# A change to a kernel

A Trainium2 kernel in Tile. Each change is traced through the code before it is run; then its result is given, and at the end why.

## The inputs

From the reference program:

~~~python
kernel_name = 'mk_adj_preln_d1_adj_512_0e1a82'
def setup_inputs(seed: int = 0):
    np.random.seed(seed)
    _w = jnp.asarray
    def _rec_inputs():
        import jax
        import jax.numpy as jnp
        _gk = jax.random.key(seed)
        x = -1.394e-06 + 0.9999 * jax.random.normal(jax.random.fold_in(_gk, 1), (32, 512, 512), jnp.float32)
        _a = jax.random.bernoulli(jax.random.fold_in(_gk, 2), 0.0078125, (32, 512, 512))
        _a = jnp.logical_or(_a, jnp.swapaxes(_a, -1, -2))
        _a = jnp.logical_or(_a, jnp.eye(512, dtype=bool))
        adj = _a.astype(jnp.int32)
        return x, adj
    x, adj = _rec_inputs()
    def _L0_gnn_setup():
        import jax, jax.numpy as jnp
        import numpy as np
        NEG_INF = -1000000000.0
        NEG_SLOPE = 0.2
        def gat_layer(x, mask, W, a_src, a_dst, bias, concat):
            B, N, _ = x.shape
            H, F = a_src.shape
            xl = (x @ W).reshape(B, N, H, F)
            asrc = jnp.einsum('bnhf,hf->bnh', xl, a_src)
            adst = jnp.einsum('bnhf,hf->bnh', xl, a_dst)
            e = jax.nn.leaky_relu(asrc[:, :, None, :] + adst[:, None, :, :], NEG_SLOPE)
            e = jnp.where(mask[..., None], e, NEG_INF)
            attn = jax.nn.softmax(e, axis=1)
            out = jnp.einsum('bsdh,bshf->bdhf', attn, xl)
            if concat:
                out = out.reshape(B, N, H * F)
            else:
                out = out.mean(axis=2)
            return out + bias
        key = jax.random.key(seed)
        ks = jax.random.split(key, 10)
        B, N, Din, Fh, H, Dout = (8, 1024, 512, 256, 4, 512)
        s = 0.05
        return {'adj': jax.random.randint(ks[0], (B, N, N), 0, 2, dtype=jnp.int32), 'x': jax.random.normal(ks[1], (B, N, Din), dtype=jnp.float32), 'W1': jax.random.normal(ks[2], (Din, H * Fh), dtype=jnp.float32) * s, 'att_src1': jax.random.normal(ks[3], (H, Fh), dtype=jnp.float32) * s, 'att_dst1': jax.random.normal(ks[4], (H, Fh), dtype=jnp.float32) * s, 'b1': jax.random.normal(ks[5], (H * Fh,), dtype=jnp.float32) * s, 'W2': jax.random.normal(ks[6], (H * Fh, Dout), dtype=jnp.float32) * s, 'att_src2': jax.random.normal(ks[7], (1, Dout), dtype=jnp.float32) * s, 'att_dst2': jax.random.normal(ks[8], (1, Dout), dtype=jnp.float32) * s, 'b2': jax.random.normal(ks[9], (Dout,), dtype=jnp.float32) * s}
    _L0_gnn_all = _L0_gnn_setup()
    _L0_gnn_in = {k: v for k, v in _L0_gnn_all.items() if k in ('W1', 'att_src1', 'att_dst1', 'b1', 'W2', 'att_src2', 'att_dst2', 'b2', )}
    del _L0_gnn_all
    return {
        "x": x,
        "adj": adj,
        "L0_gnn_W1": _L0_gnn_in["W1"],
        "L0_gnn_att_src1": _L0_gnn_in["att_src1"],
        "L0_gnn_att_dst1": _L0_gnn_in["att_dst1"],
        "L0_gnn_b1": _L0_gnn_in["b1"],
        "L0_gnn_W2": _L0_gnn_in["W2"],
        "L0_gnn_att_src2": _L0_gnn_in["att_src2"],
        "L0_gnn_att_dst2": _L0_gnn_in["att_dst2"],
        "L0_gnn_b2": _L0_gnn_in["b2"],
    }
~~~

## The kernel

This version passes the check below.

~~~python
from contextlib import ExitStack
import concourse.bass as bass
import concourse.tile as tile
from concourse import mybir
from concourse._compat import with_exitstack
from concourse.masks import make_identity
F32 = mybir.dt.float32
BF16 = mybir.dt.bfloat16
I32 = mybir.dt.int32
AF = mybir.ActivationFunctionType
OP = mybir.AluOpType
PSUM = bass.MemoryType.PSUM
DRAM = bass.MemoryType.DRAM
P = 128
EPS = 1e-5
SLOPE = 0.2
BIG = 2.0**100
def rows_of(ap, n):
    return bass.AP(tensor=ap.tensor, offset=ap.offset, ap=[[0, n], [1, ap.shape[-1]]])
@with_exitstack
def tile_gat(
    ctx: ExitStack,
    tc: tile.TileContext,
    x: bass.AP,
    adj: bass.AP,
    w1: bass.AP,
    as1: bass.AP,
    ad1: bass.AP,
    b1: bass.AP,
    w2: bass.AP,
    as2: bass.AP,
    ad2: bass.AP,
    b2: bass.AP,
    out: bass.AP,
):
    nc = tc.nc
    B, N, D = x.shape
    H, FH = as1.shape
    HF = H * FH
    DO = w2.shape[1]
    NT = N // P
    KT = D // P
    FT = HF // P
    FPH = FH // P
    W = FH + 2
    assert N == 512 and D == 512 and DO == D and FH == 256 and H == 4
    const = ctx.enter_context(tc.tile_pool(name="const", bufs=1))
    work = ctx.enter_context(tc.tile_pool(name="work", bufs=2))
    psum = ctx.enter_context(tc.tile_pool(name="psum", bufs=1, space=PSUM))
    dram = ctx.enter_context(tc.tile_pool(name="dram", bufs=2, space=DRAM))
    identf = const.tile([P, P], F32, name="identf")
    make_identity(nc, identf)
    identb = const.tile([P, P], BF16, name="identb")
    nc.vector.tensor_copy(identb, identf)
    diag = const.tile([P, P], BF16, name="diag")
    nc.vector.tensor_scalar_mul(diag, identf, BIG)
    half = const.tile([P, NT], F32, name="half")
    nc.vector.memset(half, -0.5)
    w1_sb = const.tile([P, KT, H, W], F32, name="w1_sb")
    w2_sb = const.tile([P, FT, DO + 2], F32, name="w2_sb")
    b1_sb = const.tile([P, FT], F32, name="b1_sb")
    b2_sb = const.tile([P, DO], F32, name="b2_sb")
    xl = const.tile([P, NT, H, W + 1], F32, name="xl")
    nc.vector.memset(xl[:, :, :, W : W + 1], 1.0)
    xl2 = const.tile([P, NT, DO + 3], F32, name="xl2")
    nc.vector.memset(xl2[:, :, DO + 2 : DO + 3], 1.0)
    def weights():
        for k in range(KT):
            nc.sync.dma_start(
                w1_sb[:, k, :, 2:], w1[k * P : (k + 1) * P, :].rearrange("p (h f) -> p h f", h=H)
            )
        for a, v in enumerate((as1, ad1)):
            for h in range(H):
                bc = work.tile([P, FH], F32, tag="e2", name=f"a1_{a}_{h}", bufs=2)
                nc.sync.dma_start(bc, rows_of(v[h], P))
                for k in range(KT):
                    junk = work.tile([P, FH], F32, tag="et", name=f"j1_{a}_{h}_{k}", bufs=2)
                    nc.vector.scalar_tensor_tensor(
                        junk, w1_sb[:, k, h, 2:], 1.0, bc, op0=OP.mult, op1=OP.mult,
                        accum_out=w1_sb[:, k, h, a : a + 1],
                    )
        nc.sync.dma_start(w2_sb[:, :, 1 : DO + 1], w2.rearrange("(k p) f -> p k f", p=P))
        nc.sync.dma_start(b1_sb, b1.rearrange("(c p) -> p c", p=P))
        nc.sync.dma_start(b2_sb, rows_of(b2, P))
        for a, v in enumerate((as2, ad2)):
            bc = work.tile([P, DO], F32, tag="e2", name=f"a2_{a}", bufs=2)
            nc.sync.dma_start(bc, rows_of(v[0], P))
            at = a * (DO + 1)
            for k in range(FT):
                junk = work.tile([P, DO], F32, tag="et", name=f"j2_{a}_{k}", bufs=2)
                nc.vector.scalar_tensor_tensor(
                    junk, w2_sb[:, k, 1 : DO + 1], 1.0, bc, op0=OP.mult, op1=OP.mult,
                    accum_out=w2_sb[:, k, at : at + 1],
                )
    XT, ADJ, HT, MASK, MASKT = {}, {}, {}, {}, {}
    def load(b):
        XT[b], ADJ[b] = [], []
        for t in range(NT):
            xt = work.tile([P, D], F32, tag="x", name=f"x{b}_{t}", bufs=4)
            nc.sync.dma_start(xt, x[b, t * P : (t + 1) * P, :])
            XT[b].append(xt)
            a = work.tile([P, N], I32, tag="adj", name=f"adj{b}_{t}", bufs=2)
            nc.sync.dma_start(a, adj[b, t * P : (t + 1) * P, :])
            ADJ[b].append(a)
    def front(b):
        stats = work.tile([P, NT, nc.vector.BN_STATS_DIM], F32, tag="stats", name=f"stats{b}")
        mv = work.tile([P, NT, nc.vector.BN_AGGR_DIM], F32, tag="mv", name=f"mv{b}")
        for t in range(NT):
            nc.vector.bn_stats(stats[:, t, :], XT[b][t])
            nc.vector.bn_aggr(mv[:, t, :], stats[:, t, :])
        rstd = work.tile([P, NT], F32, tag="rstd", name=f"rstd{b}")
        nc.vector.tensor_scalar_add(rstd, mv[:, :, 1], EPS)
        nc.gpsimd.tensor_tensor(rstd, rstd, half, op=OP.pow)
        yield
        HT[b] = work.tile([P, KT, N], F32, tag="ht", name=f"ht{b}", bufs=2)
        for t in range(NT):
            hn = work.tile([P, D], F32, tag="hn", name=f"hn{b}_{t}")
            nc.vector.tensor_scalar(
                hn, XT[b][t], mv[:, t, 0:1], rstd[:, t : t + 1], op0=OP.subtract, op1=OP.mult
            )
            ps = psum.tile([P, KT, P], F32, tag="tp", name=f"pht{b}_{t}", bufs=3)
            for k in range(KT):
                nc.tensor.transpose(ps[:, k, :], hn[:, k * P : (k + 1) * P], identf)
            nc.scalar.activation(HT[b][:, :, t * P : (t + 1) * P], ps, AF.Relu)
            yield
        del XT[b]
        m = work.tile([P, NT, N], BF16, tag="m", name=f"m{b}", bufs=3)
        for t, a in enumerate(ADJ.pop(b)):
            nc.vector.tensor_scalar(m[:, t, :], a, 0.0, BIG, op0=OP.is_gt, op1=OP.mult)
        blocks = bass.AP(tensor=m.tensor, offset=m.offset, ap=[m.ap[0], [N + P, NT], [1, P]])
        nc.vector.tensor_max(blocks, blocks, diag[:, None, :].to_broadcast([P, NT, P]))
        MASK[b] = m
        yield
        MASKT[b] = work.tile([P, NT, N], BF16, tag="mt", name=f"mt{b}", bufs=2)
        for d in range(NT):
            ps = psum.tile([P, N], BF16, tag="tp", name=f"pm{b}_{d}", bufs=3)
            for t in range(NT):
                nc.tensor.transpose(
                    ps[:, t * P : (t + 1) * P], m[:, t, d * P : (d + 1) * P], identb
                )
            nc.vector.tensor_scalar_add(MASKT[b][:, d, :], ps, -BIG)
            yield
    def soft(b, layer, n, cols, give):
        name = f"{b}_{layer}"
        sc = work.tile([P, 2, n, NT], F32, tag=f"sc{layer}", name=f"sc{name}")
        cols(sc)
        sa2 = work.tile([P, n, NT], F32, tag=f"sa2{layer}", name=f"sa2{name}")
        nc.vector.tensor_scalar_mul(sa2, sc[:, 0], SLOPE)
        q = n * NT
        def spread(v, rows, per, tag, bufs):
            k = rows * NT
            ps = psum.tile([k, P], F32, tag="sc", name=f"p{tag}{name}", bufs=1)
            nc.tensor.transpose(ps, v, identf)
            sb = work.tile([k, P], F32, tag=f"r{tag}", name=f"r{tag}{name}")
            nc.vector.tensor_copy(sb, ps)
            dr = dram.tile([k, P], F32, tag=f"d{tag}", name=f"d{tag}{name}")
            nc.sync.dma_start(dr, sb)
            got = []
            for i in range(0, rows, per):
                o = work.tile([P, per, N], F32, tag=f"o{tag}", name=f"o{tag}{name}_{i}", bufs=bufs)
                nc.sync.dma_start(
                    o.rearrange("p r n -> p (r n)"),
                    bass.AP(tensor=dr.tensor, offset=dr.offset + i * N, ap=[[0, P], [1, per * N]]),
                )
                got.append(o)
            return got
        asr = spread(sc[:, 0].rearrange("p h t -> p (h t)"), n, n, "as", 1)[0]
        yield
        mx = work.tile([P, n, NT], F32, tag=f"mx{layer}", name=f"mx{name}")
        for h in range(n):
            for d in range(NT):
                junk = work.tile([P, N], BF16, tag="junk", name=f"junk{name}_{h}_{d}", bufs=1)
                nc.vector.tensor_tensor_reduce(
                    out=junk, in0=asr[:, h, :], in1=MASKT[b][:, d, :], scale=1.0, scalar=-BIG,
                    op0=OP.add, op1=OP.max, accum_out=mx[:, h, d : d + 1],
                )
                if d % 2:
                    yield
        if layer == 2:
            del MASKT[b]
        ad = sc[:, 1]
        top = work.tile([P, n, NT], F32, tag=f"top{layer}", name=f"top{name}")
        nc.vector.tensor_add(top, mx, ad)
        nc.vector.scalar_tensor_tensor(top, top, SLOPE, top, op0=OP.mult, op1=OP.max)
        r = work.tile([P, n, 2, NT], F32, tag=f"r{layer}", name=f"r{name}")
        nc.vector.tensor_sub(r[:, :, 0, :], ad, top)
        nc.vector.scalar_tensor_tensor(r[:, :, 1, :], ad, SLOPE, top, op0=OP.mult, op1=OP.subtract)
        rr = spread(r.rearrange("p h i t -> p (h i t)"), 2 * n, 2, "rr", 2)
        yield
        for h in range(n):
            p = work.tile([P, NT, N], F32, tag="p", name=f"p{name}_{h}", bufs=4)
            for t in range(0, NT, 2):
                e2 = work.tile([P, 2, N], F32, tag="e2", name=f"e2{name}_{h}_{t}", bufs=2)
                for j in range(2):
                    nc.scalar.activation(
                        p[:, t + j, :], rr[h][:, 0, :], AF.Exp, bias=sc[:, 0, h, t + j : t + j + 1]
                    )
                    nc.scalar.activation(
                        e2[:, j, :], rr[h][:, 1, :], AF.Exp, bias=sa2[:, h, t + j : t + j + 1]
                    )
                pp = p[:, t : t + 2, :]
                nc.vector.tensor_max(pp, pp, e2)
                nc.vector.tensor_tensor(pp, pp, MASK[b][:, t : t + 2, :], op=OP.min)
                yield
            give(h, p)
        if layer == 2:
            del MASK[b]
    PS1, PS2, H1 = {}, {}, {}
    def project1(b):
        ht = HT.pop(b)
        for t in range(NT):
            for hp in range(0, H, 2):
                ps = psum.tile([P, 2, 512], F32, tag="mm", name=f"pxl{b}_{t}_{hp}", bufs=2)
                for j in range(2):
                    for k in range(KT):
                        nc.tensor.matmul(
                            ps[:, j, :W], ht[:, k, t * P : (t + 1) * P], w1_sb[:, k, hp + j, :],
                            start=(k == 0), stop=(k == KT - 1),
                        )
                nc.scalar.activation(xl[:, t, hp : hp + 2, :W], ps[:, :, :W], AF.Copy)
                yield
    def cols1(sc):
        nc.vector.tensor_copy(sc, xl[:, :, :, 0:2].rearrange("p t h c -> p c h t"))
    def turn(b, h, z):
        for f in range(FPH):
            g = h * FPH + f
            ps = psum.tile([P, N], F32, tag="tp", name=f"pz{b}_{g}", bufs=3)
            for d in range(NT):
                nc.tensor.transpose(
                    ps[:, d * P : (d + 1) * P], z[:, d, f * P : (f + 1) * P], identf
                )
            bias = b1_sb[:, g : g + 1]
            e = work.tile([P, N], F32, tag="et", name=f"e{b}_{g}", bufs=2)
            nc.scalar.activation(e, ps, AF.Exp, bias=bias)
            nc.vector.tensor_scalar(e, e, 1.0, -1.0, op0=OP.min, op1=OP.add)
            nc.vector.scalar_tensor_tensor(H1[b][:, g, :], ps, bias, e, op0=OP.add, op1=OP.max)
            yield
    def gather1(b):
        H1[b] = work.tile([P, FT, N], F32, tag="h1", name=f"h1{b}", bufs=1)
        turns = []
        for h in range(H):
            p = PS1.pop((b, h))
            z = work.tile([P, NT, FH], F32, tag="z", name=f"z{b}_{h}")
            for dp in range(0, NT, 2):
                ps = psum.tile([P, 2, 512], F32, tag="mm", name=f"po{b}_{h}_{dp}", bufs=2)
                for j in range(2):
                    d = dp + j
                    for s in range(NT):
                        nc.tensor.matmul(
                            ps[:, j, : FH + 1], p[:, s, d * P : (d + 1) * P], xl[:, s, h, 2 : W + 1],
                            start=(s == 0), stop=(s == NT - 1),
                        )
                inv = work.tile([P, 2, 1], F32, tag="inv", name=f"inv{b}_{h}_{dp}", bufs=4)
                nc.vector.reciprocal(inv, ps[:, :, FH : FH + 1])
                nc.scalar.activation(z[:, dp, :], ps[:, 0, :FH], AF.Copy, scale=inv[:, 0, :])
                nc.vector.tensor_scalar_mul(z[:, dp + 1, :], ps[:, 1, :FH], inv[:, 1, :])
                if turns:
                    next(turns[0], None)
                yield
            turns = [turn(b, h, z)]
        for _ in turns[0]:
            pass
        yield
    def project2(b):
        h1 = H1.pop(b)
        for t in range(NT):
            ps = psum.tile([P, 2, 512], F32, tag="mm", name=f"pxm{b}_{t}", bufs=2)
            for k in range(FT):
                for j in range(2):
                    nc.tensor.matmul(
                        ps[:, j, : W - 1], h1[:, k, t * P : (t + 1) * P],
                        w2_sb[:, k, j * (W - 1) : (j + 1) * (W - 1)],
                        start=(k == 0), stop=(k == FT - 1),
                    )
            nc.scalar.activation(
                xl2[:, t, : DO + 2].rearrange("p (c w) -> p c w", c=2), ps[:, :, : W - 1], AF.Copy
            )
            yield
    def cols2(sc):
        nc.vector.tensor_copy(sc[:, 0, 0, :], xl2[:, :, 0])
        nc.vector.tensor_copy(sc[:, 1, 0, :], xl2[:, :, DO + 1])
    def gather2(b):
        p = PS2.pop(b)
        for d in range(NT):
            xr = work.tile([P, D], F32, tag="xr", name=f"xr{b}_{d}", bufs=3)
            nc.sync.dma_start(xr, x[b, d * P : (d + 1) * P, :])
            nc.gpsimd.tensor_tensor(xr, xr, b2_sb, op=OP.add)
            ps = psum.tile([P, 2, 512], F32, tag="mm", name=f"po2{b}_{d}", bufs=2)
            for s in range(NT):
                for j, (lo, hi) in enumerate(((1, FH + 1), (FH + 1, DO + 3))):
                    nc.tensor.matmul(
                        ps[:, j, : hi - lo], p[:, s, d * P : (d + 1) * P], xl2[:, s, lo:hi],
                        start=(s == 0), stop=(s == NT - 1),
                    )
            inv = work.tile([P, 1], F32, tag="inv2", name=f"inv2{b}_{d}", bufs=2)
            nc.vector.reciprocal(inv, ps[:, 1, FH + 1 : FH + 2])
            xv = xr.rearrange("p (c w) -> p c w", c=2)
            nc.vector.scalar_tensor_tensor(
                xv, ps[:, :, :FH], inv, xv, op0=OP.mult, op1=OP.add
            )
            nc.sync.dma_start(out[b, d * P : (d + 1) * P, :], xr)
            yield
    def keep1(b):
        return lambda h, p: PS1.__setitem__((b, h), p)
    def keep2(b):
        return lambda h, p: PS2.__setitem__(b, p)
    side = []
    def run(main, per):
        for _ in main:
            for _ in range(per):
                while side:
                    try:
                        next(side[0])
                        break
                    except StopIteration:
                        side.pop(0)
    def finish():
        while side:
            for _ in side.pop(0):
                pass
    load(0)
    weights()
    for _ in front(0):
        pass
    for i in range(-1, B + 1):
        if i + 2 < B:
            load(i + 2)
        if i + 1 < B:
            if i + 2 < B:
                side.append(front(i + 2))
            run(project1(i + 1), 2)
            finish()
            side.append(soft(i + 1, 1, H, cols1, keep1(i + 1)))
        if i >= 1:
            run(gather2(i - 1), 2)
        if 0 <= i < B:
            run(project2(i), 4)
            finish()
            side.append(soft(i, 2, 1, cols2, keep2(i)))
        if i + 1 < B:
            finish() if i < 0 else None
            if (i + 1, H - 1) not in PS1:
                s2 = side.pop() if i >= 0 else None
                finish()
                side.append(s2) if s2 else None
            run(gather1(i + 1), 1)
        finish()
_INS = ["x", "adj"] + [
    f"L0_gnn_{n}" for n in ("W1", "att_src1", "att_dst1", "b1", "W2", "att_src2", "att_dst2", "b2")
]
def kernel(**inputs):
    import numpy as _np
    import concourse.bacc as _bacc
    import concourse.tile as _tile
    from concourse import mybir as _mybir
    from concourse.bass_utils import run_bass_kernel_spmd as _run
    nc = _bacc.Bacc("TRN2", target_bir_lowering=False, num_devices=1)
    arrays, args = {}, []
    for name in _INS:
        a = _np.ascontiguousarray(inputs[name])
        arrays[f"in_{name}_dram"] = a
        args.append(
            nc.dram_tensor(f"in_{name}_dram", a.shape, _mybir.dt.from_np(a.dtype), kind="ExternalInput").ap()
        )
    shape = inputs["x"].shape
    args.append(nc.dram_tensor("out_0_dram", shape, _mybir.dt.float32, kind="ExternalOutput").ap())
    with _tile.TileContext(nc) as tc:
        tile_gat(tc, *args)
    r = _run(nc, [arrays], core_ids=[0])
    return r.results[0]["out_0_dram"]
~~~

## The check

Each version is built for the chip and then run in the instruction-level simulator with its race detector on. The run must end, and the outputs must be finite and agree with the reference within bounds. A version can fail by a data race, a semaphore race, a deadlock, NaN or inf, wrong values, a read of memory that it has not written, or a refusal by the build. The simulator fills memory that was never written with NaN and refuses most reads of bytes that still belong to an earlier tile. Tile gives a tile its slot at its first write; tiles of one tag take their slots in the order in which the code first writes them, while other ready work may be reordered; a deadlock over slots is found when the kernel is built. The race detector takes semaphore waits and drains, with what follows from them, as order. Queue order serves between TensorE's matmuls and transposes, except in the row-tile case below; on another engine it does not order a compute instruction's write after an earlier compute instruction's read, whatever the distance. It also counts as data races, when nothing orders them, two engines on one PSUM bank and 32-partition quadrant, reads included; two matmuls from different row tiles of one tiling mode into one bank and quadrant; and two Pool instructions in which different Q7 cores both read or both write the same 16 partitions, the cores being counted from each operand's start partition. A wait on an engine's compute instruction covers its earlier compute instructions. Most reads of SBUF or PSUM bytes last written under another tensor's name are refused, padding included.

## Change 1, to the kernel above

~~~diff
--- before.py
+++ after.py
@@ -64,13 +64,13 @@
     nc.vector.memset(xl[:, :, :, W : W + 1], 1.0)
     xl2 = const.tile([P, NT, DO + 3], F32, name="xl2")
     nc.vector.memset(xl2[:, :, DO + 2 : DO + 3], 1.0)
-    def weights():
+    def weights1():
         for k in range(KT):
             nc.sync.dma_start(
                 w1_sb[:, k, :, 2:], w1[k * P : (k + 1) * P, :].rearrange("p (h f) -> p h f", h=H)
             )
-        for a, v in enumerate((as1, ad1)):
-            for h in range(H):
+        for h in range(H):
+            for a, v in enumerate((as1, ad1)):
                 bc = work.tile([P, FH], F32, tag="e2", name=f"a1_{a}_{h}", bufs=2)
                 nc.sync.dma_start(bc, rows_of(v[h], P))
                 for k in range(KT):
@@ -79,6 +79,7 @@
                         junk, w1_sb[:, k, h, 2:], 1.0, bc, op0=OP.mult, op1=OP.mult,
                         accum_out=w1_sb[:, k, h, a : a + 1],
                     )
+    def weights2():
         nc.sync.dma_start(w2_sb[:, :, 1 : DO + 1], w2.rearrange("(k p) f -> p k f", p=P))
         nc.sync.dma_start(b1_sb, b1.rearrange("(c p) -> p c", p=P))
         nc.sync.dma_start(b2_sb, rows_of(b2, P))
@@ -99,10 +100,12 @@
             xt = work.tile([P, D], F32, tag="x", name=f"x{b}_{t}", bufs=4)
             nc.sync.dma_start(xt, x[b, t * P : (t + 1) * P, :])
             XT[b].append(xt)
+    def load_adj(b):
+        for t in range(NT):
             a = work.tile([P, N], I32, tag="adj", name=f"adj{b}_{t}", bufs=2)
             nc.sync.dma_start(a, adj[b, t * P : (t + 1) * P, :])
             ADJ[b].append(a)
-    def front(b):
+    def norm(b):
         stats = work.tile([P, NT, nc.vector.BN_STATS_DIM], F32, tag="stats", name=f"stats{b}")
         mv = work.tile([P, NT, nc.vector.BN_AGGR_DIM], F32, tag="mv", name=f"mv{b}")
         for t in range(NT):
@@ -118,12 +121,13 @@
             nc.vector.tensor_scalar(
                 hn, XT[b][t], mv[:, t, 0:1], rstd[:, t : t + 1], op0=OP.subtract, op1=OP.mult
             )
-            ps = psum.tile([P, KT, P], F32, tag="tp", name=f"pht{b}_{t}", bufs=3)
+            ps = psum.tile([P, KT, P], F32, tag="tp", name=f"pht{b}_{t}", bufs=2)
             for k in range(KT):
                 nc.tensor.transpose(ps[:, k, :], hn[:, k * P : (k + 1) * P], identf)
             nc.scalar.activation(HT[b][:, :, t * P : (t + 1) * P], ps, AF.Relu)
             yield
         del XT[b]
+    def masks(b):
         m = work.tile([P, NT, N], BF16, tag="m", name=f"m{b}", bufs=3)
         for t, a in enumerate(ADJ.pop(b)):
             nc.vector.tensor_scalar(m[:, t, :], a, 0.0, BIG, op0=OP.is_gt, op1=OP.mult)
@@ -133,13 +137,14 @@
         yield
         MASKT[b] = work.tile([P, NT, N], BF16, tag="mt", name=f"mt{b}", bufs=2)
         for d in range(NT):
-            ps = psum.tile([P, N], BF16, tag="tp", name=f"pm{b}_{d}", bufs=3)
+            ps = psum.tile([P, N], BF16, tag="tp", name=f"pm{b}_{d}", bufs=2)
             for t in range(NT):
                 nc.tensor.transpose(
                     ps[:, t * P : (t + 1) * P], m[:, t, d * P : (d + 1) * P], identb
                 )
             nc.vector.tensor_scalar_add(MASKT[b][:, d, :], ps, -BIG)
-            yield
+            if d % 2:
+                yield
     def soft(b, layer, n, cols, give):
         name = f"{b}_{layer}"
         sc = work.tile([P, 2, n, NT], F32, tag=f"sc{layer}", name=f"sc{name}")
@@ -147,46 +152,53 @@
         sa2 = work.tile([P, n, NT], F32, tag=f"sa2{layer}", name=f"sa2{name}")
         nc.vector.tensor_scalar_mul(sa2, sc[:, 0], SLOPE)
         q = n * NT
-        def spread(v, rows, per, tag, bufs):
+        def spread(v, rows, per, tag, bufs, more=""):
             k = rows * NT
-            ps = psum.tile([k, P], F32, tag="sc", name=f"p{tag}{name}", bufs=1)
+            ps = psum.tile([k, P], F32, tag="tp", name=f"p{tag}{name}{more}", bufs=2)
             nc.tensor.transpose(ps, v, identf)
-            sb = work.tile([k, P], F32, tag=f"r{tag}", name=f"r{tag}{name}")
+            sb = work.tile([k, P], F32, tag=f"r{tag}", name=f"r{tag}{name}{more}")
             nc.vector.tensor_copy(sb, ps)
-            dr = dram.tile([k, P], F32, tag=f"d{tag}", name=f"d{tag}{name}")
+            dr = dram.tile([k, P], F32, tag=f"d{tag}", name=f"d{tag}{name}{more}")
             nc.sync.dma_start(dr, sb)
             got = []
             for i in range(0, rows, per):
-                o = work.tile([P, per, N], F32, tag=f"o{tag}", name=f"o{tag}{name}_{i}", bufs=bufs)
+                o = work.tile([P, per, N], F32, tag=f"o{tag}", name=f"o{tag}{name}{more}_{i}", bufs=bufs)
                 nc.sync.dma_start(
                     o.rearrange("p r n -> p (r n)"),
                     bass.AP(tensor=dr.tensor, offset=dr.offset + i * N, ap=[[0, P], [1, per * N]]),
                 )
                 got.append(o)
             return got
+        yield
         asr = spread(sc[:, 0].rearrange("p h t -> p (h t)"), n, n, "as", 1)[0]
+        g = min(n, 2)
+        rr = {}
+        for h0 in range(0, n, g):
+            mx = work.tile([P, g, NT], F32, tag=f"mx{layer}", name=f"mx{name}_{h0}")
+            for h in range(h0, h0 + g):
+                for d in range(NT):
+                    junk = work.tile([P, N], BF16, tag="junk", name=f"jk{name}_{h}_{d}", bufs=1)
+                    nc.vector.tensor_tensor_reduce(
+                        out=junk, in0=asr[:, h, :], in1=MASKT[b][:, d, :], scale=1.0, scalar=-BIG,
+                        op0=OP.add, op1=OP.max, accum_out=mx[:, h - h0, d : d + 1],
+                    )
+            ad = sc[:, 1, h0 : h0 + g]
+            top = work.tile([P, g, NT], F32, tag=f"top{layer}", name=f"top{name}_{h0}")
+            nc.vector.tensor_add(top, mx, ad)
+            nc.vector.scalar_tensor_tensor(top, top, SLOPE, top, op0=OP.mult, op1=OP.max)
+            r = work.tile([P, g, 2, NT], F32, tag=f"r{layer}", name=f"r{name}_{h0}")
+            nc.vector.tensor_sub(r[:, :, 0, :], ad, top)
+            nc.vector.scalar_tensor_tensor(
+                r[:, :, 1, :], ad, SLOPE, top, op0=OP.mult, op1=OP.subtract
+            )
+            yield
+            got = spread(
+                r.rearrange("p h i t -> p (h i t)"), 2 * g, 2, "rr", 2, f"_{h0}"
+            )
+            rr.update({h0 + i: o for i, o in enumerate(got)})
         yield
-        mx = work.tile([P, n, NT], F32, tag=f"mx{layer}", name=f"mx{name}")
-        for h in range(n):
-            for d in range(NT):
-                junk = work.tile([P, N], BF16, tag="junk", name=f"junk{name}_{h}_{d}", bufs=1)
-                nc.vector.tensor_tensor_reduce(
-                    out=junk, in0=asr[:, h, :], in1=MASKT[b][:, d, :], scale=1.0, scalar=-BIG,
-                    op0=OP.add, op1=OP.max, accum_out=mx[:, h, d : d + 1],
-                )
-                if d % 2:
-                    yield
         if layer == 2:
             del MASKT[b]
-        ad = sc[:, 1]
-        top = work.tile([P, n, NT], F32, tag=f"top{layer}", name=f"top{name}")
-        nc.vector.tensor_add(top, mx, ad)
-        nc.vector.scalar_tensor_tensor(top, top, SLOPE, top, op0=OP.mult, op1=OP.max)
-        r = work.tile([P, n, 2, NT], F32, tag=f"r{layer}", name=f"r{name}")
-        nc.vector.tensor_sub(r[:, :, 0, :], ad, top)
-        nc.vector.scalar_tensor_tensor(r[:, :, 1, :], ad, SLOPE, top, op0=OP.mult, op1=OP.subtract)
-        rr = spread(r.rearrange("p h i t -> p (h i t)"), 2 * n, 2, "rr", 2)
-        yield
         for h in range(n):
             p = work.tile([P, NT, N], F32, tag="p", name=f"p{name}_{h}", bufs=4)
             for t in range(0, NT, 2):
@@ -206,25 +218,28 @@
         if layer == 2:
             del MASK[b]
     PS1, PS2, H1 = {}, {}, {}
+    turns = []
     def project1(b):
         ht = HT.pop(b)
-        for t in range(NT):
-            for hp in range(0, H, 2):
-                ps = psum.tile([P, 2, 512], F32, tag="mm", name=f"pxl{b}_{t}_{hp}", bufs=2)
-                for j in range(2):
-                    for k in range(KT):
-                        nc.tensor.matmul(
-                            ps[:, j, :W], ht[:, k, t * P : (t + 1) * P], w1_sb[:, k, hp + j, :],
-                            start=(k == 0), stop=(k == KT - 1),
-                        )
-                nc.scalar.activation(xl[:, t, hp : hp + 2, :W], ps[:, :, :W], AF.Copy)
-                yield
+        steps = [(t, hp) for t in range(NT) for hp in (0, 2)]
+        if b == 0:
+            steps = [(t, hp) for hp in (0, 2) for t in range(NT)]
+        for t, hp in steps:
+            ps = psum.tile([P, 2, 512], F32, tag="mm", name=f"pxl{b}_{t}_{hp}", bufs=3)
+            for j in range(2):
+                for k in range(KT):
+                    nc.tensor.matmul(
+                        ps[:, j, :W], ht[:, k, t * P : (t + 1) * P], w1_sb[:, k, hp + j, :],
+                        start=(k == 0), stop=(k == KT - 1),
+                    )
+            nc.scalar.activation(xl[:, t, hp : hp + 2, :W], ps[:, :, :W], AF.Copy)
+            yield
     def cols1(sc):
         nc.vector.tensor_copy(sc, xl[:, :, :, 0:2].rearrange("p t h c -> p c h t"))
     def turn(b, h, z):
         for f in range(FPH):
             g = h * FPH + f
-            ps = psum.tile([P, N], F32, tag="tp", name=f"pz{b}_{g}", bufs=3)
+            ps = psum.tile([P, N], F32, tag="tp", name=f"pz{b}_{g}", bufs=2)
             for d in range(NT):
                 nc.tensor.transpose(
                     ps[:, d * P : (d + 1) * P], z[:, d, f * P : (f + 1) * P], identf
@@ -237,12 +252,11 @@
             yield
     def gather1(b):
         H1[b] = work.tile([P, FT, N], F32, tag="h1", name=f"h1{b}", bufs=1)
-        turns = []
         for h in range(H):
             p = PS1.pop((b, h))
             z = work.tile([P, NT, FH], F32, tag="z", name=f"z{b}_{h}")
             for dp in range(0, NT, 2):
-                ps = psum.tile([P, 2, 512], F32, tag="mm", name=f"po{b}_{h}_{dp}", bufs=2)
+                ps = psum.tile([P, 2, 512], F32, tag="mm", name=f"po{b}_{h}_{dp}", bufs=3)
                 for j in range(2):
                     d = dp + j
                     for s in range(NT):
@@ -254,17 +268,22 @@
                 nc.vector.reciprocal(inv, ps[:, :, FH : FH + 1])
                 nc.scalar.activation(z[:, dp, :], ps[:, 0, :FH], AF.Copy, scale=inv[:, 0, :])
                 nc.vector.tensor_scalar_mul(z[:, dp + 1, :], ps[:, 1, :FH], inv[:, 1, :])
-                if turns:
-                    next(turns[0], None)
                 yield
-            turns = [turn(b, h, z)]
-        for _ in turns[0]:
-            pass
-        yield
+            turns.append(turn(b, h, z))
+    def x2(b):
+        if b < B - 1:
+            return xl2
+        v = bass.AP(
+            tensor=xl.tensor, offset=xl.offset, ap=[xl.ap[0], [DO + 3, NT], [1, DO + 3]]
+        )
+        return v
     def project2(b):
         h1 = H1.pop(b)
+        v = x2(b)
+        if b == B - 1:
+            nc.vector.memset(v[:, :, DO + 2 : DO + 3], 1.0)
         for t in range(NT):
-            ps = psum.tile([P, 2, 512], F32, tag="mm", name=f"pxm{b}_{t}", bufs=2)
+            ps = psum.tile([P, 2, 512], F32, tag="mm", name=f"pxm{b}_{t}", bufs=3)
             for k in range(FT):
                 for j in range(2):
                     nc.tensor.matmul(
@@ -272,24 +291,29 @@
                         w2_sb[:, k, j * (W - 1) : (j + 1) * (W - 1)],
                         start=(k == 0), stop=(k == FT - 1),
                     )
+                if k == FT // 2 - 1:
+                    yield
             nc.scalar.activation(
-                xl2[:, t, : DO + 2].rearrange("p (c w) -> p c w", c=2), ps[:, :, : W - 1], AF.Copy
-            )
-            yield
-    def cols2(sc):
-        nc.vector.tensor_copy(sc[:, 0, 0, :], xl2[:, :, 0])
-        nc.vector.tensor_copy(sc[:, 1, 0, :], xl2[:, :, DO + 1])
+                v[:, t, : DO + 2].rearrange("p (c w) -> p c w", c=2), ps[:, :, : W - 1], AF.Copy
+            )
+            yield
+    def cols2(b):
+        def cols(sc):
+            nc.vector.tensor_copy(sc[:, 0, 0, :], x2(b)[:, :, 0])
+            nc.vector.tensor_copy(sc[:, 1, 0, :], x2(b)[:, :, DO + 1])
+        return cols
     def gather2(b):
         p = PS2.pop(b)
+        v = x2(b)
         for d in range(NT):
             xr = work.tile([P, D], F32, tag="xr", name=f"xr{b}_{d}", bufs=3)
             nc.sync.dma_start(xr, x[b, d * P : (d + 1) * P, :])
             nc.gpsimd.tensor_tensor(xr, xr, b2_sb, op=OP.add)
-            ps = psum.tile([P, 2, 512], F32, tag="mm", name=f"po2{b}_{d}", bufs=2)
+            ps = psum.tile([P, 2, 512], F32, tag="mm", name=f"po2{b}_{d}", bufs=3)
             for s in range(NT):
                 for j, (lo, hi) in enumerate(((1, FH + 1), (FH + 1, DO + 3))):
                     nc.tensor.matmul(
-                        ps[:, j, : hi - lo], p[:, s, d * P : (d + 1) * P], xl2[:, s, lo:hi],
+                        ps[:, j, : hi - lo], p[:, s, d * P : (d + 1) * P], v[:, s, lo:hi],
                         start=(s == 0), stop=(s == NT - 1),
                     )
             inv = work.tile([P, 1], F32, tag="inv2", name=f"inv2{b}_{d}", bufs=2)
@@ -304,47 +328,81 @@
         return lambda h, p: PS1.__setitem__((b, h), p)
     def keep2(b):
         return lambda h, p: PS2.__setitem__(b, p)
-    side = []
-    def run(main, per):
-        for _ in main:
-            for _ in range(per):
-                while side:
-                    try:
-                        next(side[0])
-                        break
-                    except StopIteration:
-                        side.pop(0)
-    def finish():
-        while side:
-            for _ in side.pop(0):
-                pass
+    def step(g):
+        if g is not None:
+            next(g, None)
+    def rest(g):
+        for _ in g or ():
+            pass
+    def turned():
+        while turns:
+            try:
+                next(turns[0])
+                return
+            except StopIteration:
+                turns.pop(0)
     load(0)
-    weights()
-    for _ in front(0):
-        pass
-    for i in range(-1, B + 1):
-        if i + 2 < B:
-            load(i + 2)
-        if i + 1 < B:
-            if i + 2 < B:
-                side.append(front(i + 2))
-            run(project1(i + 1), 2)
-            finish()
-            side.append(soft(i + 1, 1, H, cols1, keep1(i + 1)))
-        if i >= 1:
-            run(gather2(i - 1), 2)
-        if 0 <= i < B:
-            run(project2(i), 4)
-            finish()
-            side.append(soft(i, 2, 1, cols2, keep2(i)))
-        if i + 1 < B:
-            finish() if i < 0 else None
-            if (i + 1, H - 1) not in PS1:
-                s2 = side.pop() if i >= 0 else None
-                finish()
-                side.append(s2) if s2 else None
-            run(gather1(i + 1), 1)
-        finish()
+    weights1()
+    rest(norm(0))
+    load_adj(0)
+    rest(masks(0))
+    weights2()
+    soft1, soft2 = {}, {}
+    with tc.manual_schedule(engines={mybir.EngineType.PE}):
+        for i in range(-1, B + 1):
+            front = i + 2 < B
+            nm = norm(i + 2) if front else None
+            mk = masks(i + 2) if front else None
+            s2 = soft2.get(i - 1)
+            if front:
+                load(i + 2)
+                load_adj(i + 2)
+                step(nm)
+            if i + 1 < B:
+                for n, _ in enumerate(project1(i + 1)):
+                    if n < 2:
+                        turned()
+                    if n < 3:
+                        step(s2)
+                    step(nm if n < 5 else mk)
+                soft1[i + 1] = soft(i + 1, 1, H, cols1, keep1(i + 1))
+            s1 = soft1.get(i + 1)
+            step(s1)
+            rest(s2)
+            last = i == B - 1
+            if last:
+                for _ in range(2):
+                    turned()
+            stages = [gather2(i - 1)] if i >= 1 else []
+            if 0 <= i < B:
+                stages.insert(0 if last else 1, project2(i))
+            n = 0
+            for g in stages:
+                for _ in g:
+                    n += 1
+                    if n in (1, 6, 8):
+                        step(s1)
+                    elif n > 8:
+                        step(s1)
+                        step(s1)
+                    if last and n == 8:
+                        soft2[i] = soft(i, 2, 1, cols2(i), keep2(i))
+                        step(soft2[i])
+                        step(soft2[i])
+                    if last and n == 10:
+                        step(soft2[i])
+            rest(s1)
+            if 0 <= i < B and not last:
+                soft2[i] = soft(i, 2, 1, cols2(i), keep2(i))
+                step(soft2[i])
+            if i + 1 < B:
+                for n, _ in enumerate(gather1(i + 1)):
+                    if n >= 2:
+                        turned()
+                    if n in (1, 4):
+                        step(soft2.get(i))
+            elif i < B:
+                rest(soft2[i])
 _INS = ["x", "adj"] + [
     f"L0_gnn_{n}" for n in ("W1", "att_src1", "att_dst1", "b1", "W2", "att_src2", "att_dst2", "b2")
 ]
~~~

### Trace

1. The diff in order.
   - `weights` splits into `weights1` and `weights2`; the head loop becomes the outer one. Tags `e2`, `et`.
   - `load` splits off `load_adj`; `front` becomes `norm` and `masks`. Tag `tp` goes from bufs 3 to 2; `masks` yields on odd `d`.
   - `spread` moves its PSUM tile from tag `sc` (1 bank) to `tp`; `soft` does heads in groups of two, with `rr` spread per group.
   - `project1` gets a step list; tag `mm` goes to bufs 3.
   - `turns` becomes global; `gather1` no longer drains it.
   - `x2(b)` is a view on `xl` for the last batch; `project2`, `cols2` and `gather2` use it; `project2` yields mid-chain.
   - The driver is new, inside `tc.manual_schedule(engines={mybir.EngineType.PE})`.

2. Setup. `load(0)` creates `ADJ[0]` before `load_adj(0)` appends. `weights1` fills `w1_sb` columns 0 and 1 for all 4 heads and 4 k before `project1(0)`. `weights2` fills `w2_sb`, `b1_sb` and `b2_sb` before any turn or `project2`. Nothing is missing here.

3. PSUM banks. `mm` is [P,2,512] F32, 2 banks, times 3 gives 6; `tp` is at most 2 KiB, one bank, times 2 gives 2. The sum is exactly 8, since `sc` is gone. It fits.

4. Operands of the new `spread`. For layer 1 `k` is 4*4=16, for a group 2*2*4=16, for layer 2 it is 4 and 8. A transpose of [128,16] into [16,128] is legal on TensorE, and VectorE copies it to SBUF. The DRAM read `offset + i * N` with i in (0, 2) covers 16*128=2048 elements. In range.

5. Does the alias in `x2` read or destroy live bytes? `xl` holds 4*4*259=4144 elements per partition, the view 4*515=2060. For b=31, `project2(31)` runs at i=31, after `gather1(31)` at i=30, and no later `project1` exists. The ones column is written by the memset under `xl`'s own name. `gather2(30)` still reads `xl2`. Closed.

6. Generator counts. `gather1` yields 8 times; `turned()` at n=2..7 gives heads 0, 1 and 2 two steps each. Head 3's two steps come in the next iteration at `if n < 2: turned()`, or in the `last` pair, before `project2`. `soft` layer 2 takes 6 steps: for all but the last two batches, one at creation, two in `gather1`, three at n=0,1,2 of `project1`. `PS2` is filled before `gather2`. The counts agree.

7. Slots of `p`, bufs 4. The order is h0..h3 of layer 1, then one layer 2 tile. Layer 1 of i+1, h3, takes the slot of layer 2 of i-1, which `gather2(i-1)` frees, ahead of `gather1(i+1)` on PE. The `orr` tiles (bufs 2) wait only on exps of earlier heads. No cycle there.

8. Now the mask slots. `MASKT[b] = work.tile(... tag="mt" ... bufs=2)` is unchanged. Who holds the two slots when `masks(i + 2)` first writes? Take i=0. `MASKT[0]` was made in the setup, and `MASKT[1]` in iteration -1 during `project1(0)` at n=6,7. In iteration 0, during `project1(1)`, `step(nm if n < 5 else mk)` gives n=5 to the `m` tile, n=6 to d=0,1 and n=7 to d=2,3 of `MASKT[2]`. That third `mt` tile needs the slot of `MASKT[0]`.

9. When is `MASKT[0]` released? Its readers are the reduces with `in1=MASKT[b][:, d, :]` in `soft(0, 1, ...)` and `soft(0, 2, ...)`; only under `layer == 2` comes `del MASKT[b]`. `soft2[0]` is created in iteration 0 after the `stages` loop. Its reduces run at its second step, in `gather1(1)` at n=1. They need `asr`, hence a PE transpose in `spread`, and `sc` from `cols2`, hence `xl2` from `project2(0)`. So the release of `MASKT[0]` needs PE matmuls of `project2(0)` and the transpose of layer 2's `asr`.

10. What waits on `MASKT[2]` before that? Four `pm2_d` tiles in tag `tp`, bufs 2. `pm2_0` and `pm2_1` are written by TensorE and take both slots once earlier tiles drain. Each is freed only by `nc.vector.tensor_scalar_add(MASKT[b][:, d, :], ps, -BIG)`, whose output is the tile still waiting for its `mt` slot. `pm2_2` therefore cannot get a `tp` slot.

11. Can other PE work pass `pm2_2`? The driver holds PE under `manual_schedule`, read from its name and argument as PE in program order. Then `project2(0)` sits behind `pm2_2`'s transposes, and the cycle closes: `pm2_2` waits for `tp`, `tp` for `MASKT[2]`, that for layer 2's reduces, those for `project2(0)`, which is behind `pm2_2`.

12. Does the cycle depend on that reading of `manual_schedule`? Suppose PE could be reordered so that `project2(0)` ran. Layer 2's `asr` for batch 0 is now a `tp` tile, first written in code after `pm2_2` and `pm2_3`. Tiles of one tag get first writes in code order, so it cannot pass them. The cycle closes a second way.

13. Why did the earlier version escape with the same `mt` bufs=2? There `spread` used tag `sc`, so layer 2's transpose did not queue behind `pm` tiles; `project2(0)` used `mm` and PE was not held to order. `pm2_3` waited on the third `tp` slot, the reduces for batch 0 completed, `MASKT[0]` was freed, and work resumed. Both exits are removed by this change, which settles the difference.

14. Other places, briefly. `m` has bufs 3: `m2` fits a third slot at i=0, and later `m(i+2)` waits on `soft2(i-1)`, finished at n=2. `project2`'s mid-chain yields interleave only work on other banks, and each `j` has its own bank. Neither adds a fault.

15. Weighing. The cycle over `mt` and `tp` at batch 2's masks is certain on every schedule, and slots are resolved when the kernel is built, before anything runs. No other fault competes. The forecast is a deadlock reported by the build.

Verdict before the run: it deadlocks (chance of passing: 4 in 100).

### Result

The version deadlocked.

~~~text
DeadlockException: Deadlock detected!
Tile xr0_3_1666 (needed by I-1667, InstDMACopy from kernel.py::310) is waiting for a slot of tag 'xr' of pool 'work' (bufs=3); all of that tag's slots are held by xr0_0_1587, xr0_1_1634, xr0_2_1650.
Tile adj3_2_1389 (needed by I-1390, InstDMACopy from kernel.py::106) is waiting for a slot of tag 'adj' of pool 'work' (bufs=2); all of that tag's slots are held by adj3_0_1385, adj3_1_1387.
Tile m3_1532 (needed by I-1533, InstTensorScalarPtr from kernel.py::133) is waiting for a slot of tag 'm' of pool 'work' (bufs=3); all of that tag's slots are held by m0_231, m1_425, m2_917.
Tile hn3_2_1486 (needed by I-1487, InstTensorScalarPtr from kernel.py::121) is waiting for a slot of tag 'hn' of pool 'work' (bufs=2); all of that tag's slots are held by hn3_0_1434, hn3_1_1468.
Tile x4_2_2060 (needed by I-2061, InstDMACopy from kernel.py::101) is waiting for a slot of tag 'x' of pool 'work' (bufs=4); all of that tag's slots are held by x3_2_1381, x3_3_1383, x4_0_2056, x4_1_2058.
Tile mt2_933 (needed by I-939, InstTensorScalarPtr from kernel.py::145) is waiting for a slot of tag 'mt' of pool 'work' (bufs=2); all of that tag's slots are held by mt0_237, mt1_441.
Tile pm2_2_956 (needed by I-957, InstMatmult from kernel.py::142) is waiting for a slot of tag 'tp' of pool 'psum' (bufs=2); all of that tag's slots are held by pm2_0_934, pm2_1_940.
If the tiles on a line above must be live at the same time, raise bufs= for their tag or give some of them another tag.
  line 425, in kernel: with _tile.TileContext(nc) as tc:
~~~

## Trying a fix

Steps 8 to 12 found it: mt2_933 waits for mt0_237 and mt1_441, and pm2_2_956 for pm2_0_934 and pm2_1_940. The masks' transposes must follow the layer 2 reduces in PE order; a third mt buffer would exceed SBUF by about 2 KB.

~~~diff
--- before.py
+++ after.py
@@ -365,5 +365,6 @@
                     if n < 3:
                         step(s2)
-                    step(nm if n < 5 else mk)
+                    if n < 6:
+                        step(nm if n < 5 else mk)
                 soft1[i + 1] = soft(i + 1, 1, H, cols1, keep1(i + 1))
             s1 = soft1.get(i + 1)
@@ -402,4 +403,6 @@
                     if n in (1, 4):
                         step(soft2.get(i))
+                    if n in (5, 7):
+                        step(mk)
             elif i < B:
                 rest(soft2[i])
~~~

The m tile is still made at n=5 of project1; both transpose pairs now follow the layer 2 reduces emitted at n=1 of gather1, so MASKT[i] can be released first. MASKT[i+2] is read only in the next iteration. Buffer counts stay unchanged. Walking the p, orr, oas, z and h1 slots shows no cycle. The risk is a second fault under the manual PE order or in the alias on xl, which the deadlock hid. Chance of passing: 85 in 100.

The patched version passed the check.

The run confirms that moving the two transpose pairs into `gather1` ends the deadlock; the patched version was not run on a chip. The patch cures the fault. It takes those transposes out of `project1`'s interleaving and puts them into `gather1`'s. "must follow" is too strong, since freeing 2 KB would admit a third `mt` buffer; no run tested that total. "read only in the next iteration" is false: layer 2's reduces read `MASKT[i+2]` an iteration later still.

## Why change 1 failed

The deciding rule comes from the stated Tile behaviour: a slot is granted at a tile's first write, and first writes of one tag keep code order. A tile that waits for a slot therefore deadlocks when all of that tag's slots are held and, for each holder, something that its last reader needs is itself forced to wait behind the waiting tile, here by the first-write order of the shared tag `tp`. Standing earlier in code is not a fault by itself, since other ready work may be reordered: the version before the change also wrote `MASKT[2]` ahead of `project2(0)` in code. Before the change `spread` had its own tag `sc`, and the driver had no `manual_schedule` block, so the early mask transposes could wait harmlessly.

On a chip. The build stops while the instructions are being ordered, so no program exists and nothing reaches a chip.

The trace in hindsight. Steps 8 to 10 decided it, and step 12 made it certain: `tp` order alone closes the cycle. The message confirms the holders of `mt` and `tp`, and the patched version passed with no buffer count changed.

Step 13 slips in "`pm2_3` waited on the third `tp` slot": with bufs=3, `pm2_0` to `pm2_2` fill all three slots, and `pm2_3`, the fourth tile, waits for whichever frees first.

Step 11 rests on a guess, the meaning of `manual_schedule` read "from its name and argument"; the message does not settle it, and step 12 does without it. No second fault showed.

To carry over. When a change moves a producer in the emission order, merges tags or lowers bufs, list for each tag the tile that needs one slot more than bufs. Check that nothing which the last readers of the holder to be freed need is forced to queue behind that tile, through a shared tag or through an engine held to an order. It is enough, though not required, that those last readers and all that they need come earlier in code.
